# A change to a kernel

A Trainium2 kernel in raw Bass. Each change is traced through the code before it is run; then its result is given, and at the end why.

## The inputs

From the reference program:

~~~python
kernel_name = 'mk_sandwich_d1_jaxref_r2_cc0a2e'
_drawn_inputs = setup_inputs
def setup_inputs(seed: int=0):
    np.random.seed(seed)
    _w = jnp.asarray
    def _L0_attn_setup():
        import jax, jax.numpy as jnp
        import numpy as np
        B, S, D = (8, 1024, 512)
        key = jax.random.key(seed)
        x = jax.random.normal(key, (B, S, D), dtype=jnp.float32)
        return {'x': x}
    _L0_attn_in = _L0_attn_setup()
    def _L0_ffn_setup():
        import jax, jax.numpy as jnp
        import numpy as np
        NUM_EXPERTS = 8
        TOP_K = 2
        D_MODEL = 512
        EXPERT_CAP = 256
        B, S = (4, 1024)
        key = jax.random.key(seed)
        ks = jax.random.split(key, 4)
        scale = 1.0 / np.sqrt(D_MODEL)
        x = jax.random.normal(ks[0], (B, S, D_MODEL), dtype=jnp.float32)
        gate_w = jax.random.normal(ks[1], (D_MODEL, NUM_EXPERTS), dtype=jnp.float32) * scale
        w1 = jax.random.normal(ks[2], (NUM_EXPERTS, D_MODEL, EXPERT_CAP), dtype=jnp.float32) * scale
        b1 = jnp.zeros((NUM_EXPERTS, EXPERT_CAP), dtype=jnp.float32)
        w2 = jax.random.normal(ks[3], (NUM_EXPERTS, EXPERT_CAP, D_MODEL), dtype=jnp.float32) * (1.0 / np.sqrt(EXPERT_CAP))
        b2 = jnp.zeros((NUM_EXPERTS, D_MODEL), dtype=jnp.float32)
        return {'x': x, 'gate_w': gate_w, 'w1': w1, 'b1': b1, 'w2': w2, 'b2': b2}
    _L0_ffn_in = _L0_ffn_setup()
    _d = {'L0_attn_x': _L0_attn_in['x'], 'L0_ffn_gate_w': _L0_ffn_in['gate_w'], 'L0_ffn_w1': _L0_ffn_in['w1'], 'L0_ffn_b1': _L0_ffn_in['b1'], 'L0_ffn_w2': _L0_ffn_in['w2'], 'L0_ffn_b2': _L0_ffn_in['b2']}
    _x0 = _d['L0_attn_x']
    _d['L0_attn_x'] = jax.random.normal(jax.random.fold_in(jax.random.key(seed), 1), (8, 1024, 512), dtype=_x0.dtype)
    del _x0
    return _d
def setup_inputs(seed=0):
    import zlib
    import numpy as np
    out = dict(_drawn_inputs(seed))
    spreads = {'L0_ffn_b1': (0.0, 0.1), 'L0_ffn_b2': (0.0, 0.1)}
    factors = {}
    for name, (base, spread) in spreads.items():
        noise = np.random.default_rng([zlib.crc32(name.encode()), seed]).standard_normal(out[name].shape)
        drawn = base * np.exp(spread * noise) if base else spread * noise
        out[name] = jnp.asarray(drawn.astype(out[name].dtype))
    for name, factor in factors.items():
        out[name] = (out[name] * factor).astype(out[name].dtype)
    return out
~~~

## The kernel

This version passes the check below. Parts that the changes do not touch are left out, as marked.

~~~python
from contextlib import ExitStack
import numpy as np
import concourse.bass as bass
from concourse import mybir
F32 = mybir.dt.float32
F16 = mybir.dt.float16
U32 = mybir.dt.uint32
I32 = mybir.dt.int32
ALU = mybir.AluOpType
ACT = mybir.ActivationFunctionType
X = mybir.AxisListType.X
P = 128
SLOT = 256
EPS = 1e-5
PSCALE = 1024.0
WSCALE = 64.0
FAR = -1e30
def attention_then_experts(nc, x, gate_w, w1, b1, w2, b2, out):
    B, S, D = x.shape
    E, _, H = w1.shape
    T = S // P
    KD = D // P
    MH = H // P
    NTOK = B * S
    NT = B * T
    CAP = NTOK + SLOT
    G = 2 * NTOK // SLOT + E - 1
    ROW = D + 8
    HALF = 512
# ... lines 30 to 33 left out
    lists = nc.dram_tensor("slot_lists", (E * CAP + (E - 1) * SLOT, ROW), F32, kind="Internal").ap()
    acc = nc.dram_tensor("expert_sum", (NTOK + SLOT, D), F32, kind="Internal").ap()
    mid = nc.dram_tensor("after_attention", (NTOK, D), F32, kind="Internal").ap()
# ... lines 37 to 40 left out
    with ExitStack() as ctx:
        def sem(name):
            return ctx.enter_context(nc.semaphore(name))
        def sb(name, shape, dt, where=ctx):
            return where.enter_context(nc.sbuf_tensor(name, shape, dt))
        def bank(name, where=ctx, shape=(P, HALF)):
            return where.enter_context(nc.psum_tensor(name, list(shape), F32))
        ident = sb("ident", [P, P], F32)
        before = sb("before", [P, P], F16)
        ones = sb("ones", [P, P], F16)
        pow_exp = sb("pow_exp", [P, T], F32)
        rev = sb("rev", [P, E], F32)
        gate = sb("gate", [P, KD, E], F32)
        b1_col = sb("b1_col", [P, E * MH], F32)
        tok_w = sb("tok_w", [P, NT], F32)
        pad = sb("pad", [P, 2, ROW], F32)
        token = sb("token", [P, T], F32)
        carry = sb("carry", [P, E], F32)
        lg = sb("lg", [P, T, E], F32)
        lg2 = sb("lg2", [P, T, E], F32)
        lgd = sb("lgd", [P, T, E], F32)
        lge = sb("lge", [P, T, E], F32)
        eq = sb("eq", [P, T, E], F32)
        first = sb("first", [P, T, E], F32)
        second = sb("second", [P, T, E], F32)
        chosen = sb("chosen", [P, T, E], F16)
        gnum = sb("gnum", [P, T, E], F32)
        place = sb("place", [P, T, E], F32)
        place1 = sb("place1", [P, T, E], F32)
        place2 = sb("place2", [P, T, E], F32)
        top = sb("top", [P, 6, T], F32)
        slot_f = sb("slot_f", [P, T, 2], F32)
        slot = sb("slot", [P, 2, T, 2], U32)
# ... lines 74 to 102 left out
        tab_i2 = sb("tab_i2", [1, E], I32)
        tile_row = sb("tile_row", [1, G], I32)
        tile_e = sb("tile_e", [1, G], I32)
        QT = 4
        FB = 8
        EARLY = FB * QT
        assert EARLY <= (G - 3) // 2
# ... lines 110 to 179 left out
        ztr_done, zT_done, gate_done, lg_done = sem("ztr_done"), sem("zT_done"), sem("gate_done"), sem("lg_done")
        lgd_done, lge_done = sem("lgd_done"), sem("lge_done")
        route, chosen_done, rank_done, slot_done = sem("route"), sem("chosen_done"), sem("rank_done"), sem("slot_done")
        scat = [[sem(f"scat{i}_{t}") for t in range(T)] for i in range(2)]
        slot_f_done = sem("slot_f_done")
        pads_at, pads_out, tab_step, tab_done = sem("pads_at"), sem("pads_out"), sem("tab_step"), sem("tab_done")
        w_in = [sem(f"w_in{i}") for i in range(4)]
        whi_done, wlo_done, b_in = sem("whi_done"), sem("wlo_done"), sem("b_in")
# ... lines 188 to 200 left out
        NCONST = 11
        ROUTE = 19
        TAB = 9
        SH = SLOT // P
        STAGES = 2 * E
        SPLIT = STAGES // T
        assert SPLIT * T == STAGES and SPLIT == 2
        NF = NT // QT
        assert NF == 2 * FB
        def batches(eng, one):
            one(0, 0, 0)
            one(1, 0, 1)
            with eng.Fori(1, B // 2 - 1) as h:
                one(2 * h, h, 0)
                one(2 * h + 1, h, 1)
            one(B - 2, B // 2 - 1, 0)
            one(B - 1, B // 2 - 1, 1)
        def is_first(b):
            return isinstance(b, int) and b == 0
        def is_last(b):
            return isinstance(b, int) and b == B - 1
        Y_AHEAD = {2: (0, 1), 3: (2,), 4: (3,), 5: (4,), 6: (5,), 7: (6, 7)}
# ... lines 223 to 232 left out
        def _(sp):
# ... lines 234 to 247 left out
            def load_weights(i):
                if i >= 4:
                    sp.wait_ge(wlo_done, i - 3)
                e, second_w = i // 2, i % 2
                src = (w2[e].rearrange("(m p) d -> p m d", p=P) if second_w
                       else w1[e].rearrange("(k p) h -> p k h", p=P))
                sp.dma_start(stage[:, i % 4, :].rearrange("p (k h) -> p k h", k=MH if second_w else KD),
                             src).then_inc(w_in[i % 4], 16)
            def batch(b, h, par):
                last = is_last(b)
                if not (isinstance(b, int) and b >= B - 2):
                    sp.wait_ge(yT_done, T * (b + 1))
                    sp.wait_ge(ylo_done, T * (b + 1))
                    sp.dma_start(y[:, par, :, :], x_v[bass.ds(b + 2, 1)].rearrange("b p t d -> p (b t) d")
                                 ).then_inc(x_in[par], 16)
                if last:
                    sp.wait_ge(plo_done, NT)
                    sp.wait_ge(ylo_done, NT)
                    for i in range(2):
                        load_weights(i)
                for t in range(T):
                    m = T * b + t
                    sp.wait_ge(x1_done, m + 1)
                    sp.dma_start(mid_t[bass.ds(m, 1)].rearrange("n p d -> p (n d)"),
                                 x1[:, t % 2, :]).then_inc(mid_out[t % 2], 16)
                    if not (last and t >= T - 2):
                        sp.dma_start(xres[:, t % 2, :], xt_v[bass.ds(m + 2, 1)].rearrange("n p d -> p (n d)")
                                     ).then_inc(xres_in[t % 2], 16)
                    if last:
                        for i in range(SPLIT * t + 2, min(SPLIT * t + 4, STAGES)):
                            load_weights(i)
            batches(sp, batch)
            sp.wait_ge(pv_done, NT)
            for t in range(T):
                sp.wait_ge(scat[0][t], 32 * B // 2)
# ... lines 283 to 288 left out
            for i in range(2):
                sp.wait_ge(mid_out[i], 16 * NT // 2)
            for par in range(2):
                for t in range(T):
# ... lines 293 to 329 left out
        def _(pool):
# ... lines 331 to 340 left out
            pool.iota(token[:, :], pattern=[[P, T]], base=-S, channel_multiplier=1,
                      allow_small_or_imprecise_dtypes=True).then_inc(consts, 1)
            pool.iota(carry[:, :], pattern=[[CAP, E]], base=0, channel_multiplier=0,
                      allow_small_or_imprecise_dtypes=True).then_inc(consts, 1)
            pool.iota(rev[:, :], pattern=[[-1, E]], base=E, channel_multiplier=0,
                      allow_small_or_imprecise_dtypes=True).then_inc(consts, 1)
            pool.iota(pad[:, :, D:D + 1].bitcast(U32).rearrange("p s r -> p (s r)"), pattern=[[P, 2]], base=NTOK,
                      channel_multiplier=1).then_inc(consts, 1)
            pool.iota(tab["g"][:, :], pattern=[[1, G]], base=0, channel_multiplier=0,
                      allow_small_or_imprecise_dtypes=True).then_inc(tab_step, 1)
            def power(out, in_, wait, n, done):
                pool.wait_ge(wait, n)
                pool.tensor_tensor(out, in_, pow_exp[:, 0:in_.shape[1]], ALU.pow).then_inc(done, 1)
            def scatter(q, par, t):
                pool.wait_ge(slot_done, q + 1)
                pool.nop(nofuse=True)
                for k in range(2):
                    pool.indirect_dma_start(out=lists, in_=z[:, par, t, :], in_offset=None,
                                            out_offset=bass.IndirectOffsetOnAxis(ap=slot[:, par, t, k:k + 1], axis=0)
                                            ).then_inc(scat[par][t], 16)
            SEND = {2: (0,), 3: (1,), 4: (2, 3), 5: (4,), 6: (5, 6), 7: (7,)}
            def batch(b, h, par):
                for j in range(T):
                    if not is_first(b):
                        pool.wait_ge(pv_done, T * b)
                    pool.wait_ge(yhi_done, T * b + j + 1)
                    pool.tensor_tensor(y_lo[:, j, :], y[:, par, j, :], y_hi[:, par, j, :], ALU.subtract).then_inc(ylo_done, 1)
                if not is_last(b):
                    power(rstd_x[:, :], var_x[:, :], ln1_var, b + 2, ln1_rstd)
                for t in range(T):
                    m = T * b + t
                    power(rstd_c[:, t:t + 1], var_c[:, t:t + 1], c_var, m + 1, c_rstd)
                    if t:
                        power(rstd_z[:, t - 1:t], var_z[:, t - 1:t], z_var, m, z_rstd)
                    pool.wait_ge(ctxn_done, m + 1)
                    half_batch = T // 2
                    pool.wait_ge(xres_in[t % 2], 16 * (half_batch * b + t // 2 + 1))
                    if t >= 2 or not is_first(b):
                        pool.wait_ge(mid_out[t % 2], 16 * (half_batch * b + t // 2))
                        pool.wait_ge(z_done, m - 1)
                    pool.tensor_tensor(x1[:, t % 2, :], xres[:, t % 2, :], ctxn[:, t % 2, :], ALU.add).then_inc(x1_done, 1)
                    if t == T - 1:
                        power(rstd_z[:, t:t + 1], var_z[:, t:t + 1], z_var, m + 1, z_rstd)
                    if not is_first(b):
                        for u in SEND.get(t, ()):
                            scatter(b - 1, 1 - par, u)
            power(rstd_x[:, :], var_x[:, :], ln1_var, 1, ln1_rstd)
            batches(pool, batch)
            for t in range(T):
                scatter(B - 1, 1, t)
            def add_rows(g, par):
                pool.wait_ge(who_done, g + 1)
                for s in range(SH):
# ... lines 394 to 428 left out
        def _(act):
            def norm_x(q, par, t):
                act.wait_ge(ln1_off, q + 1)
                act.activation(y[:, par, t, :], y[:, par, t, :], ACT.Identity, bias=off_x[:, t:t + 1],
                               scale=rstd_x[:, t:t + 1]).then_inc(y_done, 1)
# ... lines 434 to 450 left out
            def copy_zT(q, t):
                act.wait_ge(ztr_done, T * q + t + 1)
                act.activation(zT[:, :], z_ps[:, :], ACT.Copy).then_inc(zT_done, 1)
            def copy_logits(q, t):
                act.wait_ge(gate_done, T * q + t + 1)
                if t == 0 and not is_first(q):
                    act.wait_ge(chosen_done, q)
                act.activation(lg[:, t, :], z_ps[:, 0:E], ACT.Copy).then_inc(lg_done, 1)
            def p_high(b, j):
                act.wait_ge(inv_done, T * b + j + 1)
                act.activation(p_hi[:, j, :], p32[:, j % 3, :], ACT.Copy, scale=pinv[:, j:j + 1]).then_inc(phi_done, 1)
            def weights_high(i):
                e, dst = i // 2, (w2_hi if i % 2 else w1_hi)
                act.wait_ge(w_in[i % 4], 16 * (i // 4 + 1))
                act.activation(dst[:, e, :], stage[:, i % 4, :], ACT.Copy, scale=WSCALE).then_inc(whi_done, 1)
            def router_exp(q):
                act.wait_ge(lgd_done, q + 1)
                act.activation(lge[:, :, :], lgd[:, :, :], ACT.Exp).then_inc(lge_done, 1)
            def tail(q, h, par, j):
                if j < 3:
                    copy_zT(q, T - 3 + j)
                    copy_logits(q, T - 3 + j)
                if j == 0:
                    norm_z(q, h, par, T - 1)
            def batch(b, h, par):
# ... lines 476 to 495 left out
                AHEAD = 4
# ... lines 497 to 499 left out
                for t in range(1, T + 1):
# ... lines 501 to 512 left out
                            norm_x(b + 1, 1 - par, t - 1 + AHEAD)
                        y_high(b + 1, 1 - par, t - 1)
                    else:
                        for i in range(SPLIT * (t - 1), SPLIT * t):
                            weights_high(i)
            for t in range(T):
                norm_x(0, 0, t)
            for t in range(T):
                yT_high(0, t)
                y_high(0, 0, t)
            batches(act, batch)
            for j in range(T):
                tail(B - 1, B // 2 - 1, 1, j)
            router_exp(B - 1)
            act.wait_ge(b_in, 32)
            act.wait_ge(tab_done, 1)
            def slots_high(g, par):
# ... lines 530 to 569 left out
        def _(dve):
# ... lines 571 to 613 left out
            def row_sum(b, j):
                n = T * b + j
                dve.wait_ge(exp_done, n + 1)
                dve.tensor_scalar(psum_sc[:, j:j + 1], psum_row[:, j:j + 1], 1.0 / PSCALE, None, ALU.mult).then_inc(sum_done, 1)
                dve.wait_ge(sum_done, n + 1)
                dve.reciprocal(pinv[:, j:j + 1], psum_sc[:, j:j + 1]).then_inc(inv_done, 1)
            def p_low(b, j):
                dve.wait_ge(phi_done, T * b + j + 1)
                dve.scalar_tensor_tensor(p_lo[:, j, :], p32[:, j % 3, :], pinv[:, j:j + 1], p_hi[:, j, :],
                                         ALU.mult, ALU.subtract).then_inc(plo_done, 1)
            def weights_low(i):
                e, lo, hi = i // 2, (w2_lo if i % 2 else w1_lo), (w2_hi if i % 2 else w1_hi)
                dve.wait_ge(whi_done, i + 1)
                dve.scalar_tensor_tensor(lo[:, e, :], stage[:, i % 4, :], WSCALE, hi[:, e, :],
                                         ALU.mult, ALU.subtract).then_inc(wlo_done, 1)
            def wide(col):
                return col.unsqueeze(2).broadcast_to([P, T, E])
            def across(row):
                return row.unsqueeze(1).broadcast_to([P, T, E])
            def router(q, par, part):
                base = ROUTE * q
                flat = "p t e -> p (t e)"
                if part == 0:
                    dve.wait_ge(lg_done, T * (q + 1))
                    dve.tensor_reduce(top[:, 0, :], lg[:, :, :], X, ALU.max).then_inc(route, 1)
                    dve.wait_ge(route, base + 1)
                    dve.tensor_tensor(lgd[:, :, :], lg[:, :, :], wide(top[:, 0, :]), ALU.subtract).then_inc(lgd_done, 1)
                    dve.tensor_tensor(eq[:, :, :], lg[:, :, :], wide(top[:, 0, :]), ALU.is_equal).then_inc(route, 1)
                    dve.wait_ge(route, base + 2)
                    dve.tensor_tensor(gnum[:, :, :], eq[:, :, :], across(rev[:, :]), ALU.mult).then_inc(route, 1)
                    dve.wait_ge(route, base + 3)
                    dve.tensor_reduce(top[:, 1, :], gnum[:, :, :], X, ALU.max).then_inc(route, 1)
                    dve.wait_ge(route, base + 4)
                    dve.tensor_tensor(first[:, :, :], across(rev[:, :]), wide(top[:, 1, :]), ALU.is_equal).then_inc(route, 1)
                    dve.wait_ge(route, base + 5)
                    dve.scalar_tensor_tensor(lg2[:, :, :].rearrange(flat), first[:, :, :].rearrange(flat), FAR,
                                             lg[:, :, :].rearrange(flat), ALU.mult, ALU.add).then_inc(route, 1)
                    dve.wait_ge(route, base + 6)
                    dve.tensor_reduce(top[:, 2, :], lg2[:, :, :], X, ALU.max).then_inc(route, 1)
                    dve.wait_ge(route, base + 7)
                    dve.tensor_tensor(eq[:, :, :], lg2[:, :, :], wide(top[:, 2, :]), ALU.is_equal).then_inc(route, 1)
                    dve.wait_ge(route, base + 8)
                    dve.tensor_tensor(gnum[:, :, :], eq[:, :, :], across(rev[:, :]), ALU.mult).then_inc(route, 1)
                    dve.wait_ge(route, base + 9)
                    dve.tensor_reduce(top[:, 3, :], gnum[:, :, :], X, ALU.max).then_inc(route, 1)
                    dve.wait_ge(route, base + 10)
                    dve.tensor_tensor(second[:, :, :], across(rev[:, :]), wide(top[:, 3, :]), ALU.is_equal).then_inc(route, 1)
                    dve.wait_ge(route, base + 11)
                    dve.tensor_tensor(chosen[:, :, :], first[:, :, :], second[:, :, :], ALU.add).then_inc(chosen_done, 1)
                if part == 1:
                    dve.wait_ge(lge_done, q + 1)
                    dve.wait_ge(chosen_done, q + 1)
                    dve.tensor_tensor(gnum[:, :, :], chosen[:, :, :], lge[:, :, :], ALU.mult).then_inc(route, 1)
                    dve.tensor_reduce(top[:, 4, :], lge[:, :, :], X, ALU.add).then_inc(route, 1)
                    dve.wait_ge(route, base + 13)
                    dve.tensor_reduce(top[:, 5, :], gnum[:, :, :], X, ALU.add).then_inc(route, 1)
                    dve.reciprocal(top[:, 0, :], top[:, 4, :]).then_inc(route, 1)
                    dve.wait_ge(route, base + 15)
                    dve.tensor_tensor(tok_w[:, bass.ds(T * q, T)], top[:, 5, :], top[:, 0, :], ALU.mult).then_inc(route, 1)
                if part == 2:
                    dve.wait_ge(rank_done, q + 1)
                    dve.tensor_tensor(place[:, :, :], z_ps[:, 0:T * E].rearrange("p (t e) -> p t e", e=E),
                                      across(carry[:, :]), ALU.add).then_inc(route, 1)
                    dve.wait_ge(route, base + 17)
                    dve.tensor_tensor(carry[:, :], carry[:, :], z_ps[:, T * E:T * E + E], ALU.add).then_inc(route, 1)
                    dve.tensor_tensor(place1[:, :, :], place[:, :, :], first[:, :, :], ALU.mult)
                    dve.tensor_tensor(place2[:, :, :], place[:, :, :], second[:, :, :], ALU.mult)
                    dve.tensor_scalar(token[:, :], token[:, :], float(S), None, ALU.add).then_inc(route, 1)
                    dve.wait_ge(route, base + 19)
                    dve.tensor_reduce(slot_f[:, :, 0], place1[:, :, :], X, ALU.add)
                    dve.tensor_reduce(slot_f[:, :, 1], place2[:, :, :], X, ALU.add).then_inc(slot_f_done, 1)
                    dve.tensor_copy(z[:, par, :, D:D + 1].bitcast(U32), token[:, :].unsqueeze(2))
                    dve.wait_ge(slot_f_done, q + 1)
                    dve.tensor_copy(slot[:, par, :, :], slot_f[:, :, :]).then_inc(slot_done, 1)
            def z_offset(b, t):
                offset(mv_z, rstd_z, off_z, z_rstd, z_off, t, T * b + t)
            def batch(b, h, par):
                next_h = h + par
                if not is_first(b):
                    z_step(T * b - 1, T - 1)
                    z_offset(b - 1, T - 1)
                for j in range(T):
                    n = T * b + j
                    dve.wait_ge(s_done, n + 1)
                    dve.tensor_reduce(neg_max[:, j:j + 1], s_ps[j % 2][:, :], X, ALU.max, negate=True).then_inc(max_done, 1)
                    if j:
                        row_sum(b, j - 1)
                    if j >= 2:
                        p_low(b, j - 2)
                    if not is_last(b):
                        if j < 2:
                            ln1_stat(b + 1, next_h, 1 - par, range(j * T // 2, (j + 1) * T // 2))
                        if j == 2:
                            ln1_moments(b + 1)
                        if j == 5:
                            ln1_offset(b + 1)
                row_sum(b, T - 1)
                p_low(b, T - 2)
                p_low(b, T - 1)
                if not is_first(b):
                    router(b - 1, 1 - par, 0)
                for t in range(1, T + 1):
                    c_step(T * b + t - 1, t - 1)
                    if t >= 2:
                        z_step(T * b + t - 2, t - 2)
                    if not is_last(b):
                        for u in Y_AHEAD.get(t, ()):
                            yT_low(b + 1, u)
                    offset(mv_c, rstd_c, off_c, c_rstd, c_off, t - 1, T * b + t - 1)
                    if t >= 2:
                        z_offset(b, t - 2)
                    if t <= 2 and not is_first(b):
                        router(b - 1, 1 - par, t)
                    if is_last(b):
                        for i in range(SPLIT * (t - 1), SPLIT * t):
                            weights_low(i)
            ln1_stat(0, 0, 0, range(T))
            ln1_moments(0)
            ln1_offset(0)
            for t in range(T):
# ... lines 734 to 736 left out
            z_step(NT - 1, T - 1)
            z_offset(B - 1, T - 1)
            for part in range(3):
                router(B - 1, 1, part)
            lists_at = tab["cnt"]
            dve.wait_ge(slot_done, B)
            dve.tensor_copy(pad_row[:, :], carry[0:1, :]).then_inc(pads_at, 1)
            dve.scalar_tensor_tensor(lists_at[:, :], rev[0:1, :], float(CAP), carry[0:1, :],
                                     ALU.mult, ALU.add).then_inc(tab_step, 1)
            dve.wait_ge(tab_step, 2)
            dve.tensor_scalar(tab_i[:, :], lists_at[:, :], float(SLOT - 1 - E * CAP), None, ALU.add).then_inc(tab_step, 1)
            dve.wait_ge(tab_step, 3)
            dve.tensor_scalar(tab_i2[:, :], tab_i[:, :], SLOT.bit_length() - 1, None, ALU.logical_shift_right).then_inc(tab_step, 1)
            dve.wait_ge(tab_step, 4)
            dve.tensor_copy(tab["tiles"][:, :], tab_i2[:, :]).then_inc(tab_step, 1)
            dve.wait_ge(tab_step, 5)
            dve.tensor_tensor_scan(tab["end"][:, :], tab["ones"][:, :], tab["tiles"][:, :], 0.0, ALU.mult, ALU.add).then_inc(tab_step, 1)
            dve.wait_ge(tab_step, 6)
            dve.tensor_tensor(tab_big[:, :, :], tab["g"][:, :].unsqueeze(2).broadcast_to([1, G, E]),
# ... lines 756 to 758 left out
            dve.tensor_tensor(tab_big2[:, :, :], tab_big[:, :, :],
                              tab["tiles"][:, :].unsqueeze(1).broadcast_to([1, G, E]), ALU.mult).then_inc(tab_step, 1)
            dve.wait_ge(tab_step, 8)
            dve.tensor_reduce(tab_k[:, :], tab_big2[:, :, :], X, ALU.add).then_inc(tab_step, 1)
            dve.wait_ge(tab_step, 9)
            dve.tensor_tensor(tab_r[:, :], tab["g"][:, :], tab_k[:, :], ALU.subtract).then_inc(tab_step, 1)
            dve.tensor_scalar(tab_c[:, :], tab_e[:, :], float(CAP), None, ALU.mult).then_inc(tab_step, 1)
            dve.wait_ge(tab_step, 11)
            dve.scalar_tensor_tensor(tile_row[:, :], tab_r[:, :], float(SLOT), tab_c[:, :], ALU.mult, ALU.add)
            dve.tensor_scalar(tile_e[:, :], tab_e[:, :], float(E - 1), None, ALU.min).then_inc(tab_done, 1)
            dve.wait_ge(b_in, 32)
            dve.wait_ge(tab_done, 1)
            def slots_low(g, par):
                for c in range(2):
                    dve.wait_ge(shi_done, 2 * g + c + 1)
                    cols = slice(c * HALF, (c + 1) * HALF)
                    dve.tensor_tensor(s_lo[:, par, cols], tr_ps[c][:, :], s_hi[:, par, cols], ALU.subtract).then_inc(slo_done, 1)
                dve.tensor_copy(who_all[:, bass.ds(SH * g, SH)].unsqueeze(2), zin[:, par, :, D:D + 1].bitcast(U32)).then_inc(who_in, 1)
            def split_hidden(g, par):
                dve.wait_ge(gelu_done, MH * (g + 1))
# ... lines 779 to 837 left out
        def _(pe):
# ... lines 839 to 845 left out
                for k in range(KD):
                    last = pe.transpose(yt_ps[t % 2][:, k * P:(k + 1) * P], y[:, par, t, k * P:(k + 1) * P], ident[:, :])
                last.then_inc(yT_done, 1)
            def scores(b, j, between):
                n = T * b + j
                if j == 0:
                    pe.wait_ge(yT_lo_done, T * (b + 1))
                if not isinstance(n, int) or n >= 2:
                    pe.wait_ge(exp_done, n - 1)
                row = s_ps[j % 2]
                mine = slice(j * P, (j + 1) * P)
                chunks = [(max(j * P, c * HALF), (c + 1) * HALF) for c in range(2) if (c + 1) * HALF > j * P]
                for c, (lo, hi) in enumerate(chunks):
                    if c == len(chunks) - 1:
                        between()
                    for k in range(KD):
                        for i, (l, r) in enumerate(((yT_hi, yT_hi), (yT_hi, yT_lo), (yT_lo, yT_hi))):
                            last = pe.matmul(row[:, lo:hi], l[:, k, mine], r[:, k, lo:hi],
                                             start=(k == 0 and i == 0), stop=(k == KD - 1 and i == 2))
                if j:
                    pe.wait_ge(above_done, (T - 1) * b + j)
                for i in range(j):
                    last = pe.transpose(row[:, i * P:(i + 1) * P],
                                        above[i][:, (j - i - 1) * P:(j - i) * P], ident[:, :])
                last.then_inc(s_done, 1)
            def context(b, par, t, js):
                m = T * b + t
                if 0 in js and (not isinstance(m, int) or m >= 2):
                    pe.wait_ge(ctxn_done, m - 1)
                rows = slice(t * P, (t + 1) * P)
                for j in js:
                    if t < 2:
                        pe.wait_ge(plo_done, T * b + j + 1)
                        pe.wait_ge(ylo_done, T * b + j + 1)
                    for i, (l, r) in enumerate(((p_hi, y_hi[:, par]), (p_hi, y_lo), (p_lo, y_hi[:, par]))):
                        last = pe.matmul(c_ps[t % 2][:, :], l[:, j, rows], r[:, j, :],
                                         start=(j == 0 and i == 0), stop=(j == T - 1 and i == 2))
                if T - 1 in js:
                    last.then_inc(pv_done, 1)
            def transpose_z(q, par, t):
                m = T * q + t
                pe.wait_ge(z_done, m + 1)
                if not isinstance(m, int) or m:
                    pe.wait_ge(lg_done, m)
                if t == 0 and not is_first(q):
                    pe.wait_ge(slot_done, q)
                for k in range(KD):
                    last = pe.transpose(z_ps[:, k * P:(k + 1) * P], z[:, par, t, k * P:(k + 1) * P], ident[:, :])
                last.then_inc(ztr_done, 1)
            def logits(q, t):
                pe.wait_ge(zT_done, T * q + t + 1)
                for k in range(KD):
                    last = pe.matmul(z_ps[:, 0:E], zT[:, k * P:(k + 1) * P], gate[:, k, :],
                                     start=(k == 0), stop=(k == KD - 1))
                last.then_inc(gate_done, 1)
            def ranks(q):
                pe.wait_ge(lg_done, T * (q + 1))
                pe.wait_ge(chosen_done, q + 1)
                flat = chosen[:, :, :].rearrange("p t e -> p (t e)")
                W = T * E
                pe.matmul(z_ps[:, 0:W], before[:, :], flat, start=True, stop=False, skip_group_check=True)
                for s in range(1, T):
                    pe.matmul(z_ps[:, s * E:W], ones[:, :], flat[:, 0:W - s * E], start=False,
                              stop=(s == T - 1), skip_group_check=True)
                for s in range(T):
                    last = pe.matmul(z_ps[:, W:W + E], ones[:, :], flat[:, s * E:(s + 1) * E],
                                     start=(s == 0), stop=(s == T - 1), skip_group_check=True)
                last.then_inc(rank_done, 1)
            def batch(b, h, par):
                for j in range(T):
                    late = not is_first(b) and j < 3
                    scores(b, j, (lambda: transpose_z(b - 1, 1 - par, T - 3 + j)) if late else (lambda: None))
                    if late:
                        logits(b - 1, T - 3 + j)
                context(b, par, 0, range(T - 1))
                context(b, par, 1, range(T // 2))
                context(b, par, 0, [T - 1])
                context(b, par, 1, range(T // 2, T))
                if not is_first(b):
                    ranks(b - 1)
                for t in range(2, T):
                    if not is_last(b):
                        for u in Y_AHEAD[t]:
                            transpose_y(b + 1, 1 - par, u)
                    context(b, par, t, range(T // 2))
                    if t >= 3:
                        transpose_z(b, par, t - 3)
                    context(b, par, t, range(T // 2, T))
                    if t >= 3:
                        logits(b, t - 3)
# ... lines 936 to 938 left out
            for t in range(T):
                transpose_y(0, 0, t)
            batches(pe, batch)
            for t in range(T - 3, T):
                transpose_z(B - 1, 1, t)
                logits(B - 1, t)
            ranks(B - 1)
            pe.wait_ge(wlo_done, STAGES)
            pe.wait_ge(tab_done, 1)
            pe.wait_ge(rank_done, B)
            pe.wait_ge(slot_done, B)
            def transpose_slots(g, par):
                odd = g % 2 if isinstance(g, int) else par
                count = (g // 2 + 1) * 16 if isinstance(g, int) else 8 * (g - par) + 16
# ... lines 953 to 1001 left out
_INS = ["L0_attn_x", "L0_ffn_gate_w", "L0_ffn_w1", "L0_ffn_b1", "L0_ffn_w2", "L0_ffn_b2"]
def kernel(**inputs):
# ... lines 1004 to 1008 left out
    for name in _INS:
        a = _np.ascontiguousarray(inputs[name])
        arrays[f"in_{name}"] = a
        args.append(nc.dram_tensor(f"in_{name}", a.shape, mybir.dt.from_np(a.dtype), kind="ExternalInput").ap())
    result = nc.dram_tensor("out_0", inputs["L0_attn_x"].shape, F32, kind="ExternalOutput").ap()
# ... lines 1014 to 1017 left out
~~~

## The check

Each version is built for the chip and then run in the instruction-level simulator with its race detector on. The run must end, and the outputs must be finite and agree with the reference within bounds. A version can fail by a data race, a semaphore race, a deadlock, NaN or inf, wrong values, a read of memory that it has not written, or a refusal by the build. The simulator fills memory that was never written with NaN and refuses most reads of bytes that still belong to an earlier tile. The race detector takes semaphore waits and drains, with what follows from them, as order. Queue order serves between TensorE's matmuls and transposes, except in the row-tile case below; on another engine it does not order a compute instruction's write after an earlier compute instruction's read, whatever the distance. It also counts as data races, when nothing orders them, two engines on one PSUM bank and 32-partition quadrant, reads included; two matmuls from different row tiles of one tiling mode into one bank and quadrant; and two Pool instructions in which different Q7 cores both read or both write the same 16 partitions, the cores being counted from each operand's start partition. A wait on an engine's compute instruction covers its earlier compute instructions. Most reads of SBUF or PSUM bytes last written under another tensor's name are refused, padding included.

## Change 1, to the kernel above

~~~diff
--- before.py
+++ after.py
@@ -103,6 +103,7 @@
         tab_i2 = sb("tab_i2", [1, E], I32)
         tile_row = sb("tile_row", [1, G], I32)
         tile_e = sb("tile_e", [1, G], I32)
+        CUT = T // 2
         QT = 4
         FB = 8
         EARLY = FB * QT
@@ -181,7 +182,7 @@
         lgd_done, lge_done = sem("lgd_done"), sem("lge_done")
         route, chosen_done, rank_done, slot_done = sem("route"), sem("chosen_done"), sem("rank_done"), sem("slot_done")
         scat = [[sem(f"scat{i}_{t}") for t in range(T)] for i in range(2)]
-        slot_f_done = sem("slot_f_done")
+        slot_f_done, token_done = sem("slot_f_done"), sem("token_done")
         pads_at, pads_out, tab_step, tab_done = sem("pads_at"), sem("pads_out"), sem("tab_step"), sem("tab_done")
         w_in = [sem(f"w_in{i}") for i in range(4)]
         whi_done, wlo_done, b_in = sem("whi_done"), sem("wlo_done"), sem("b_in")
@@ -203,8 +204,10 @@
         TAB = 9
         SH = SLOT // P
         STAGES = 2 * E
-        SPLIT = STAGES // T
-        assert SPLIT * T == STAGES and SPLIT == 2
+        SPLIT = 2
+        UNDER = 6
+        def split_under(t):
+            return range(SPLIT * (t - 1), SPLIT * t) if t <= UNDER else ()
         NF = NT // QT
         assert NF == 2 * FB
         def batches(eng, one):
@@ -263,19 +266,19 @@
                 if last:
                     sp.wait_ge(plo_done, NT)
                     sp.wait_ge(ylo_done, NT)
-                    for i in range(2):
+                    for i in range(4):
                         load_weights(i)
                 for t in range(T):
                     m = T * b + t
+                    if last and t:
+                        for i in range(SPLIT * t + 2, min(SPLIT * t + 4, STAGES)):
+                            load_weights(i)
                     sp.wait_ge(x1_done, m + 1)
                     sp.dma_start(mid_t[bass.ds(m, 1)].rearrange("n p d -> p (n d)"),
                                  x1[:, t % 2, :]).then_inc(mid_out[t % 2], 16)
                     if not (last and t >= T - 2):
                         sp.dma_start(xres[:, t % 2, :], xt_v[bass.ds(m + 2, 1)].rearrange("n p d -> p (n d)")
                                      ).then_inc(xres_in[t % 2], 16)
-                    if last:
-                        for i in range(SPLIT * t + 2, min(SPLIT * t + 4, STAGES)):
-                            load_weights(i)
             batches(sp, batch)
             sp.wait_ge(pv_done, NT)
             for t in range(T):
@@ -351,8 +354,8 @@
             def power(out, in_, wait, n, done):
                 pool.wait_ge(wait, n)
                 pool.tensor_tensor(out, in_, pow_exp[:, 0:in_.shape[1]], ALU.pow).then_inc(done, 1)
-            def scatter(q, par, t):
-                pool.wait_ge(slot_done, q + 1)
+            def scatter(n, par, t):
+                pool.wait_ge(slot_done, n + 1)
                 pool.nop(nofuse=True)
                 for k in range(2):
                     pool.indirect_dma_start(out=lists, in_=z[:, par, t, :], in_offset=None,
@@ -387,7 +390,7 @@
             power(rstd_x[:, :], var_x[:, :], ln1_var, 1, ln1_rstd)
             batches(pool, batch)
             for t in range(T):
-                scatter(B - 1, 1, t)
+                scatter(B - 1 if t < CUT else B, 1, t)
             def add_rows(g, par):
                 pool.wait_ge(who_done, g + 1)
                 for s in range(SH):
@@ -463,9 +466,9 @@
                 e, dst = i // 2, (w2_hi if i % 2 else w1_hi)
                 act.wait_ge(w_in[i % 4], 16 * (i // 4 + 1))
                 act.activation(dst[:, e, :], stage[:, i % 4, :], ACT.Copy, scale=WSCALE).then_inc(whi_done, 1)
-            def router_exp(q):
-                act.wait_ge(lgd_done, q + 1)
-                act.activation(lge[:, :, :], lgd[:, :, :], ACT.Exp).then_inc(lge_done, 1)
+            def router_exp(n, lo=0, hi=T):
+                act.wait_ge(lgd_done, n + 1)
+                act.activation(lge[:, lo:hi, :], lgd[:, lo:hi, :], ACT.Exp).then_inc(lge_done, 1)
             def tail(q, h, par, j):
                 if j < 3:
                     copy_zT(q, T - 3 + j)
@@ -513,8 +516,10 @@
                             norm_x(b + 1, 1 - par, t - 1 + AHEAD)
                         y_high(b + 1, 1 - par, t - 1)
                     else:
-                        for i in range(SPLIT * (t - 1), SPLIT * t):
+                        for i in split_under(t):
                             weights_high(i)
+                        if t == T - 1:
+                            router_exp(B - 1, 0, CUT)
             for t in range(T):
                 norm_x(0, 0, t)
             for t in range(T):
@@ -523,7 +528,9 @@
             batches(act, batch)
             for j in range(T):
                 tail(B - 1, B // 2 - 1, 1, j)
-            router_exp(B - 1)
+            router_exp(B, CUT, T)
+            for i in range(SPLIT * UNDER, STAGES):
+                weights_high(i)
             act.wait_ge(b_in, 32)
             act.wait_ge(tab_done, 1)
             def slots_high(g, par):
@@ -627,64 +634,70 @@
                 dve.scalar_tensor_tensor(lo[:, e, :], stage[:, i % 4, :], WSCALE, hi[:, e, :],
                                          ALU.mult, ALU.subtract).then_inc(wlo_done, 1)
             def wide(col):
-                return col.unsqueeze(2).broadcast_to([P, T, E])
-            def across(row):
-                return row.unsqueeze(1).broadcast_to([P, T, E])
-            def router(q, par, part):
-                base = ROUTE * q
+                return col.unsqueeze(2).broadcast_to([P, col.shape[1], E])
+            def across(row, tiles):
+                return row.unsqueeze(1).broadcast_to([P, tiles, E])
+            def router(q, par, part, n=None, lo=0, hi=T):
+                n = q if n is None else n
+                base = ROUTE * n
+                tiles = slice(lo, hi)
+                W = (hi - lo) * E
                 flat = "p t e -> p (t e)"
                 if part == 0:
-                    dve.wait_ge(lg_done, T * (q + 1))
-                    dve.tensor_reduce(top[:, 0, :], lg[:, :, :], X, ALU.max).then_inc(route, 1)
+                    dve.wait_ge(lg_done, T * q + hi)
+                    dve.tensor_reduce(top[:, 0, tiles], lg[:, tiles, :], X, ALU.max).then_inc(route, 1)
                     dve.wait_ge(route, base + 1)
-                    dve.tensor_tensor(lgd[:, :, :], lg[:, :, :], wide(top[:, 0, :]), ALU.subtract).then_inc(lgd_done, 1)
-                    dve.tensor_tensor(eq[:, :, :], lg[:, :, :], wide(top[:, 0, :]), ALU.is_equal).then_inc(route, 1)
+                    dve.tensor_tensor(lgd[:, tiles, :], lg[:, tiles, :], wide(top[:, 0, tiles]), ALU.subtract).then_inc(lgd_done, 1)
+                    dve.tensor_tensor(eq[:, tiles, :], lg[:, tiles, :], wide(top[:, 0, tiles]), ALU.is_equal).then_inc(route, 1)
                     dve.wait_ge(route, base + 2)
-                    dve.tensor_tensor(gnum[:, :, :], eq[:, :, :], across(rev[:, :]), ALU.mult).then_inc(route, 1)
+                    dve.tensor_tensor(gnum[:, tiles, :], eq[:, tiles, :], across(rev[:, :], hi - lo), ALU.mult).then_inc(route, 1)
                     dve.wait_ge(route, base + 3)
-                    dve.tensor_reduce(top[:, 1, :], gnum[:, :, :], X, ALU.max).then_inc(route, 1)
+                    dve.tensor_reduce(top[:, 1, tiles], gnum[:, tiles, :], X, ALU.max).then_inc(route, 1)
                     dve.wait_ge(route, base + 4)
-                    dve.tensor_tensor(first[:, :, :], across(rev[:, :]), wide(top[:, 1, :]), ALU.is_equal).then_inc(route, 1)
+                    dve.tensor_tensor(first[:, tiles, :], across(rev[:, :], hi - lo), wide(top[:, 1, tiles]), ALU.is_equal).then_inc(route, 1)
                     dve.wait_ge(route, base + 5)
-                    dve.scalar_tensor_tensor(lg2[:, :, :].rearrange(flat), first[:, :, :].rearrange(flat), FAR,
-                                             lg[:, :, :].rearrange(flat), ALU.mult, ALU.add).then_inc(route, 1)
+                    dve.scalar_tensor_tensor(lg2[:, tiles, :].rearrange(flat), first[:, tiles, :].rearrange(flat), FAR,
+                                             lg[:, tiles, :].rearrange(flat), ALU.mult, ALU.add).then_inc(route, 1)
                     dve.wait_ge(route, base + 6)
-                    dve.tensor_reduce(top[:, 2, :], lg2[:, :, :], X, ALU.max).then_inc(route, 1)
+                    dve.tensor_reduce(top[:, 2, tiles], lg2[:, tiles, :], X, ALU.max).then_inc(route, 1)
                     dve.wait_ge(route, base + 7)
-                    dve.tensor_tensor(eq[:, :, :], lg2[:, :, :], wide(top[:, 2, :]), ALU.is_equal).then_inc(route, 1)
+                    dve.tensor_tensor(eq[:, tiles, :], lg2[:, tiles, :], wide(top[:, 2, tiles]), ALU.is_equal).then_inc(route, 1)
                     dve.wait_ge(route, base + 8)
-                    dve.tensor_tensor(gnum[:, :, :], eq[:, :, :], across(rev[:, :]), ALU.mult).then_inc(route, 1)
+                    dve.tensor_tensor(gnum[:, tiles, :], eq[:, tiles, :], across(rev[:, :], hi - lo), ALU.mult).then_inc(route, 1)
                     dve.wait_ge(route, base + 9)
-                    dve.tensor_reduce(top[:, 3, :], gnum[:, :, :], X, ALU.max).then_inc(route, 1)
+                    dve.tensor_reduce(top[:, 3, tiles], gnum[:, tiles, :], X, ALU.max).then_inc(route, 1)
                     dve.wait_ge(route, base + 10)
-                    dve.tensor_tensor(second[:, :, :], across(rev[:, :]), wide(top[:, 3, :]), ALU.is_equal).then_inc(route, 1)
+                    dve.tensor_tensor(second[:, tiles, :], across(rev[:, :], hi - lo), wide(top[:, 3, tiles]), ALU.is_equal).then_inc(route, 1)
                     dve.wait_ge(route, base + 11)
-                    dve.tensor_tensor(chosen[:, :, :], first[:, :, :], second[:, :, :], ALU.add).then_inc(chosen_done, 1)
+                    dve.tensor_tensor(chosen[:, tiles, :], first[:, tiles, :], second[:, tiles, :], ALU.add).then_inc(chosen_done, 1)
                 if part == 1:
-                    dve.wait_ge(lge_done, q + 1)
-                    dve.wait_ge(chosen_done, q + 1)
-                    dve.tensor_tensor(gnum[:, :, :], chosen[:, :, :], lge[:, :, :], ALU.mult).then_inc(route, 1)
-                    dve.tensor_reduce(top[:, 4, :], lge[:, :, :], X, ALU.add).then_inc(route, 1)
+                    dve.wait_ge(lge_done, n + 1)
+                    dve.wait_ge(chosen_done, n + 1)
+                    dve.tensor_tensor(gnum[:, tiles, :], chosen[:, tiles, :], lge[:, tiles, :], ALU.mult).then_inc(route, 1)
+                    dve.tensor_reduce(top[:, 4, tiles], lge[:, tiles, :], X, ALU.add).then_inc(route, 1)
                     dve.wait_ge(route, base + 13)
-                    dve.tensor_reduce(top[:, 5, :], gnum[:, :, :], X, ALU.add).then_inc(route, 1)
-                    dve.reciprocal(top[:, 0, :], top[:, 4, :]).then_inc(route, 1)
+                    dve.tensor_reduce(top[:, 5, tiles], gnum[:, tiles, :], X, ALU.add).then_inc(route, 1)
+                    dve.reciprocal(top[:, 0, tiles], top[:, 4, tiles]).then_inc(route, 1)
                     dve.wait_ge(route, base + 15)
-                    dve.tensor_tensor(tok_w[:, bass.ds(T * q, T)], top[:, 5, :], top[:, 0, :], ALU.mult).then_inc(route, 1)
+                    dve.tensor_tensor(tok_w[:, bass.ds(T * q + lo, hi - lo)], top[:, 5, tiles], top[:, 0, tiles], ALU.mult).then_inc(route, 1)
                 if part == 2:
-                    dve.wait_ge(rank_done, q + 1)
-                    dve.tensor_tensor(place[:, :, :], z_ps[:, 0:T * E].rearrange("p (t e) -> p t e", e=E),
-                                      across(carry[:, :]), ALU.add).then_inc(route, 1)
+                    dve.wait_ge(rank_done, n + 1)
+                    dve.tensor_tensor(place[:, tiles, :], z_ps[:, 0:W].rearrange("p (t e) -> p t e", e=E),
+                                      across(carry[:, :], hi - lo), ALU.add).then_inc(route, 1)
                     dve.wait_ge(route, base + 17)
-                    dve.tensor_tensor(carry[:, :], carry[:, :], z_ps[:, T * E:T * E + E], ALU.add).then_inc(route, 1)
-                    dve.tensor_tensor(place1[:, :, :], place[:, :, :], first[:, :, :], ALU.mult)
-                    dve.tensor_tensor(place2[:, :, :], place[:, :, :], second[:, :, :], ALU.mult)
-                    dve.tensor_scalar(token[:, :], token[:, :], float(S), None, ALU.add).then_inc(route, 1)
+                    dve.tensor_tensor(carry[:, :], carry[:, :], z_ps[:, W:W + E], ALU.add).then_inc(route, 1)
+                    if lo == 0:
+                        dve.tensor_scalar(token[:, :], token[:, :], float(S), None, ALU.add).then_inc(token_done, 1)
+                    dve.tensor_tensor(place1[:, tiles, :], place[:, tiles, :], first[:, tiles, :], ALU.mult)
+                    dve.tensor_tensor(place2[:, tiles, :], place[:, tiles, :], second[:, tiles, :], ALU.mult).then_inc(route, 1)
                     dve.wait_ge(route, base + 19)
-                    dve.tensor_reduce(slot_f[:, :, 0], place1[:, :, :], X, ALU.add)
-                    dve.tensor_reduce(slot_f[:, :, 1], place2[:, :, :], X, ALU.add).then_inc(slot_f_done, 1)
-                    dve.tensor_copy(z[:, par, :, D:D + 1].bitcast(U32), token[:, :].unsqueeze(2))
-                    dve.wait_ge(slot_f_done, q + 1)
-                    dve.tensor_copy(slot[:, par, :, :], slot_f[:, :, :]).then_inc(slot_done, 1)
+                    dve.tensor_reduce(slot_f[:, tiles, 0], place1[:, tiles, :], X, ALU.add)
+                    dve.tensor_reduce(slot_f[:, tiles, 1], place2[:, tiles, :], X, ALU.add).then_inc(slot_f_done, 1)
+                    if lo == 0:
+                        dve.wait_ge(token_done, q + 1)
+                        dve.tensor_copy(z[:, par, :, D:D + 1].bitcast(U32), token[:, :].unsqueeze(2))
+                    dve.wait_ge(slot_f_done, n + 1)
+                    dve.tensor_copy(slot[:, par, tiles, :], slot_f[:, tiles, :]).then_inc(slot_done, 1)
             def z_offset(b, t):
                 offset(mv_z, rstd_z, off_z, z_rstd, z_off, t, T * b + t)
             def batch(b, h, par):
@@ -725,8 +738,13 @@
                     if t <= 2 and not is_first(b):
                         router(b - 1, 1 - par, t)
                     if is_last(b):
-                        for i in range(SPLIT * (t - 1), SPLIT * t):
+                        for i in split_under(t):
                             weights_low(i)
+                        if t == T - 1:
+                            router(b, par, 0, B - 1, 0, CUT)
+                            router(b, par, 1, B - 1, 0, CUT)
+                        if t == T:
+                            router(b, par, 2, B - 1, 0, CUT)
             ln1_stat(0, 0, 0, range(T))
             ln1_moments(0)
             ln1_offset(0)
@@ -737,9 +755,9 @@
             z_step(NT - 1, T - 1)
             z_offset(B - 1, T - 1)
             for part in range(3):
-                router(B - 1, 1, part)
+                router(B - 1, 1, part, B, CUT, T)
             lists_at = tab["cnt"]
-            dve.wait_ge(slot_done, B)
+            dve.wait_ge(slot_done, B + 1)
             dve.tensor_copy(pad_row[:, :], carry[0:1, :]).then_inc(pads_at, 1)
             dve.scalar_tensor_tensor(lists_at[:, :], rev[0:1, :], float(CAP), carry[0:1, :],
                                      ALU.mult, ALU.add).then_inc(tab_step, 1)
@@ -766,6 +784,8 @@
             dve.wait_ge(tab_step, 11)
             dve.scalar_tensor_tensor(tile_row[:, :], tab_r[:, :], float(SLOT), tab_c[:, :], ALU.mult, ALU.add)
             dve.tensor_scalar(tile_e[:, :], tab_e[:, :], float(E - 1), None, ALU.min).then_inc(tab_done, 1)
+            for i in range(SPLIT * UNDER, STAGES):
+                weights_low(i)
             dve.wait_ge(b_in, 32)
             dve.wait_ge(tab_done, 1)
             def slots_low(g, par):
@@ -846,7 +866,7 @@
                 for k in range(KD):
                     last = pe.transpose(yt_ps[t % 2][:, k * P:(k + 1) * P], y[:, par, t, k * P:(k + 1) * P], ident[:, :])
                 last.then_inc(yT_done, 1)
-            def scores(b, j, between):
+            def scores(b, j, between, fill):
                 n = T * b + j
                 if j == 0:
                     pe.wait_ge(yT_lo_done, T * (b + 1))
@@ -862,6 +882,7 @@
                         for i, (l, r) in enumerate(((yT_hi, yT_hi), (yT_hi, yT_lo), (yT_lo, yT_hi))):
                             last = pe.matmul(row[:, lo:hi], l[:, k, mine], r[:, k, lo:hi],
                                              start=(k == 0 and i == 0), stop=(k == KD - 1 and i == 2))
+                fill()
                 if j:
                     pe.wait_ge(above_done, (T - 1) * b + j)
                 for i in range(j):
@@ -898,31 +919,33 @@
                     last = pe.matmul(z_ps[:, 0:E], zT[:, k * P:(k + 1) * P], gate[:, k, :],
                                      start=(k == 0), stop=(k == KD - 1))
                 last.then_inc(gate_done, 1)
-            def ranks(q):
-                pe.wait_ge(lg_done, T * (q + 1))
-                pe.wait_ge(chosen_done, q + 1)
-                flat = chosen[:, :, :].rearrange("p t e -> p (t e)")
-                W = T * E
+            def ranks(n, taken, lo=0, hi=T):
+                pe.wait_ge(lg_done, taken)
+                pe.wait_ge(chosen_done, n + 1)
+                flat = chosen[:, lo:hi, :].rearrange("p t e -> p (t e)")
+                tiles, W = hi - lo, (hi - lo) * E
                 pe.matmul(z_ps[:, 0:W], before[:, :], flat, start=True, stop=False, skip_group_check=True)
-                for s in range(1, T):
+                for s in range(1, tiles):
                     pe.matmul(z_ps[:, s * E:W], ones[:, :], flat[:, 0:W - s * E], start=False,
-                              stop=(s == T - 1), skip_group_check=True)
-                for s in range(T):
+                              stop=(s == tiles - 1), skip_group_check=True)
+                for s in range(tiles):
                     last = pe.matmul(z_ps[:, W:W + E], ones[:, :], flat[:, s * E:(s + 1) * E],
-                                     start=(s == 0), stop=(s == T - 1), skip_group_check=True)
+                                     start=(s == 0), stop=(s == tiles - 1), skip_group_check=True)
                 last.then_inc(rank_done, 1)
+            FILL = {5: (0,), 6: (1,), 7: (2, 3)}
             def batch(b, h, par):
                 for j in range(T):
                     late = not is_first(b) and j < 3
-                    scores(b, j, (lambda: transpose_z(b - 1, 1 - par, T - 3 + j)) if late else (lambda: None))
+                    scores(b, j, (lambda: transpose_z(b - 1, 1 - par, T - 3 + j)) if late else (lambda: None),
+                           lambda: context(b, par, 0, FILL.get(j, ())))
                     if late:
                         logits(b - 1, T - 3 + j)
-                context(b, par, 0, range(T - 1))
-                context(b, par, 1, range(T // 2))
-                context(b, par, 0, [T - 1])
-                context(b, par, 1, range(T // 2, T))
+                context(b, par, 0, [4])
+                context(b, par, 1, range(5))
+                context(b, par, 0, range(5, T))
+                context(b, par, 1, range(5, T))
                 if not is_first(b):
-                    ranks(b - 1)
+                    ranks(b - 1, T * b)
                 for t in range(2, T):
                     if not is_last(b):
                         for u in Y_AHEAD[t]:
@@ -939,14 +962,16 @@
             for t in range(T):
                 transpose_y(0, 0, t)
             batches(pe, batch)
+            ranks(B - 1, NT - 3, 0, CUT)
+            pe.wait_ge(slot_done, B)
             for t in range(T - 3, T):
                 transpose_z(B - 1, 1, t)
                 logits(B - 1, t)
-            ranks(B - 1)
+            ranks(B, NT, CUT, T)
             pe.wait_ge(wlo_done, STAGES)
             pe.wait_ge(tab_done, 1)
-            pe.wait_ge(rank_done, B)
-            pe.wait_ge(slot_done, B)
+            pe.wait_ge(rank_done, B + 1)
+            pe.wait_ge(slot_done, B + 1)
             def transpose_slots(g, par):
                 odd = g % 2 if isinstance(g, int) else par
                 count = (g // 2 + 1) * 16 if isinstance(g, int) else 8 * (g - par) + 16
~~~

### Trace

1. The diff, in order:
   - CUT=4 and semaphore `token_done` are new.
   - SPLIT=2, UNDER=6, `split_under`.
   - SP loads 4 stages first, then two per t=1..6 before the `x1_done` wait.
   - Pool `scatter` takes a call number. The last scatters use B-1 for t<4, else B.
   - ACT `router_exp` takes a tile range. It runs at t=7 of the last batch for tiles 0..3 and after the tails for 4..7. Stages 12..15 move behind it.
   - DVE `router` takes `n, lo, hi`. The token add moves and signals `token_done`. The token copy into z runs only at lo==0. Half calls sit at t=7 and t=8 of the last batch. `weights_low` 12..15 move after the table.
   - PE `scores` gains `fill` (context 0, blocks 0..3, into c_ps[0]). `ranks` takes a range and runs twice at the end, in z_ps.
   - Final waits become B+1.

2. Weights. Loads number 4 + 6*2 = 16. At SP t=1, stages 4,5 need `wlo_done` 1 and 2, which DVE t=1 gives. At t=6, stages 14,15 need 11 and 12, which DVE t=6 gives (range(10,12)). At t=7 range(16,16) is empty. Could SP, now blocked ahead of its mid store, starve DVE t? DVE t runs z_step(t-2), which needs x1 of tile t-2. Its xres load was issued at SP step t-4, so no cycle. Stage slot 0 for i=12 waits w_in[0]>=64, its fourth load. Where `stage` sits in memory is left out.

3. Route counts. Part 0 gives 11, part 1 five (12..16), part 2 place 17, carry 18, place2 19. The total stays 19. The wait for base+19 is an increment on place2, which covers place1 as an earlier instruction. With n=B-1 then B, bases are 19(B-1) and 19B, contiguous. `token_done` rises once per q, since the second half skips lo==0. The wait for q+1=B is met by the first half.

4. PE fill. At j=5 context(0,(0,)) needs plo for block 0, issued at DVE j=2. At j=6 block 1 needs DVE j=3. At j=7 blocks 2,3 need DVE j=5, which needs s_done of row 5, already finished on PE. For other j, js is empty, so neither wait nor increment runs. Blocks 0..3, then 4, then 5..7 cover tile 0. Tile 1 gets 0..4 and 5..7. start is on j=0 and stop on j=7; pv_done is still incremented tile 0 first. The reuse of c_ps[0] waits for ctxn_done m-1 when block 0 is in js. The y_lo reads wait for ylo_done. This closes, apart from ACT's p_high placement, which is left out.

5. z_ps in the tail. ranks(B-1, NT-3, 0, 4) uses W=32 and columns 32:40. lg_done NT-3 means the logits of tile 4 have been copied by ACT, so the bank is free. DVE reads it, then slot_done B; PE waits for slot_done B before transposing tile 5. ACT's copy_zT follows ztr_done. The second ranks waits for lg_done NT and chosen_done B+1. Within `ranks`, the second group's start clears bits of the bank, as the Trainium skill's PSUM page describes, but the first group is already complete by then, so nothing is lost.

6. Does DVE block a needed engine? Part 0 at t=7 waits for lg_done 8(B-1)+4. PE issues logits 3 at its t=6. ACT must copy tile 3 before its router_exp at t=7; those lines are left out, though the tail begins at tile 5, so ACT copies tiles 0..4 in its batch. Part 2 at t=8 needs tile 4 copied. ACT's c and z offsets at t=8 come from DVE lines before part 2. No printed cycle appears.

7. Half slices. DVE part 0 reads lg 0..3 while ACT writes lg 4..7: disjoint. lge 0..3 is written after lgd_done B, which comes after DVE's reads for B-2. chosen is rewritten after rank_done of B-2. slot[:,1,0:4,:] is rewritten while scatters of batch B-3 once read it as offsets. The DVE text has no scat wait, so the order must arrive through ACT's norm_z of tiles 0..3, which lie ahead of the logits awaited. That leans on norm_z, whose body is left out.

8. The token copy: `dve.tensor_copy(z[:, par, :, D:D + 1].bitcast(U32), ...)` still spans all eight tiles but now runs at t=8 of the last batch with lo==0. Who still reads z[:,1,7,D]? In batch B-2, at t=7, Pool issues `scatter(B - 3, 1, 7)`: two indirect DMAs with `in_=z[:, par, t, :]`, the full ROW of 520 columns, column 512 included. Their completion shows in scat[1][7].

9. Does anything order those DMA reads before the new copy? Printed waits on scat: SP's, after its batches. Pool, DVE and PE batch bodies as printed have none. Before the change the copy came after rank_done with lg_done T*B, so after norm_z of every tile, including tile 7; norm_z rewrites z[:,1,7,0:D] and so is the natural holder of the scat wait, with h among its arguments. After the change the copy follows rank_done B, for which PE waited only for lg_done NT-3. norm_z of tile 7 is in `tail(..., 0)`, after ACT's batches, and after copy_zT of tile 5, which itself needs slot_done B, signalled after the copy. So norm_z(7) is necessarily later than the copy.

10. Could another order serve? Pool program order only covers issuing the scatter; the Trainium skill's DMA page states that the order is the completion semaphore, and that DMAs on one queue are not ordered against one another in completion. Waiting on scat[1][t] for t<=4 says nothing of scat[1][7], whose scatters Pool issues after theirs. An earlier norm_z that waits for all eight tiles would close it; its body is left out, but separate per-tile semaphores and calls per tile give no sign of that. Tile 6 is in doubt too: its norm_z may fall after ACT's tile 4 copy.

11. Remaining: the final scatters for t>=4 wait for slot_done B+1, after the second half. The carry chain runs first half then second half, so ranks stay in token order. lists_at waits for B+1. All close.

12. Ranking. Counts, deadlocks, PSUM use and values close on the printed lines. The open fault is the all-tile token copy against batch B-3's scatter reads of tile 7 (perhaps 6), for which the change removed the path through norm_z(7). The value at stake would rarely go wrong in time, since a whole batch lies between, but for this pair the detector takes only waits and drains, with what follows from them, as order. Expected: a data race on z, unless the unseen norm_z waits for all tiles early.

Verdict before the run: it fails with a data race (chance of passing: 30 in 100).

### Result

The version failed with a data race.

~~~text
RaceCondition: Single-core race (core 0)
WRITE(z) without proper synchronization with prior op READ(z) that updates scat1_6 to 96, but this WRITE only waited on scat1_6 >= 64. The prior op is SDMA packets on SWDGE queue 0 (qPoolDynamic) engines 0,1,2,3,4,5,6,7,8,9,10,11,12,13,14,15 (#93 on engine 0).
Prior Instruction I-1654 :  PL DMACopy out=[dt.float32@slot_lists_set:[[520, 69376], [1, 520]]] in=[dt.float32@z_set+7280:[[8320, 128], [1, 520]], dt.uint32@slot_set+29:[[32, 128], [1, 1]], R[Pool_last_index_1652]] queue=qPoolDynamic mode=Copy oob_is_err=True cce_op=AluOpType.bypass single_packet=False ant_dge_precooked=False  update:S[scat1_6]+=16
Current Instruction I-5485 : DVE TensorCopy wait:S[token_done]>=8 out=[dt.uint32@z_set+4672:[[8320, 128], [520, 8]]] in=[dt.float32@token_set:[[8, 128], [1, 8]]] 
~~~

## Trying a fix

Steps 8 to 10 already found this fault. I-5485 is the token copy (`token_done` >= 8, eight tiles from z+4672), and I-1654 is the read of z+7280, tile 6 of batch B-3, ending at `scat1_6` 96. The repair must split the copy by `tiles`, leaving tiles 4 to 7 until the second half.

~~~diff
--- before.py
+++ after.py
@@ -694,7 +694,6 @@
                     dve.tensor_reduce(slot_f[:, tiles, 0], place1[:, tiles, :], X, ALU.add)
                     dve.tensor_reduce(slot_f[:, tiles, 1], place2[:, tiles, :], X, ALU.add).then_inc(slot_f_done, 1)
-                    if lo == 0:
-                        dve.wait_ge(token_done, q + 1)
-                        dve.tensor_copy(z[:, par, :, D:D + 1].bitcast(U32), token[:, :].unsqueeze(2))
+                    dve.wait_ge(token_done, q + 1)
+                    dve.tensor_copy(z[:, par, tiles, D:D + 1].bitcast(U32), token[:, tiles].unsqueeze(2))
                     dve.wait_ge(slot_f_done, n + 1)
                     dve.tensor_copy(slot[:, par, tiles, :], slot_f[:, tiles, :]).then_inc(slot_done, 1)
~~~

The first copy follows logits through tile 4, hence the likely `scat` waits in `norm_z` for tiles 0 to 3. The second follows `lg_done` NT, hence all eight. Each copy precedes the `slot_done` increment its scatters await. `token_done` still rises once per batch, so both halves wait for B, already reached. The main remaining risk is a hidden race in left-out lines, such as buffers sharing memory with `stage` or reused while weight stages 12 to 15 are pending. Chance of passing: 80 in 100.

The patched version passed the check.

The pass confirms that the split copy closes the race; it was not run on a chip. It cures the fault and gives up no part of the change; tiles 4 to 7 get their token numbers in the second half. "The repair must split the copy" is too strong: DVE waits on `scat[1][t]` for the late tiles at 96 would also order it. The forecast's `scat` waits in `norm_z` are a guess, marked likely, at left-out lines.

## Why change 1 failed

The deciding rule rests on the check's terms and the Trainium skill's DMA page: a compute engine's write is ordered after a DMA's earlier read only by waits and drains, with what follows from them, such as a wait, its own or one it follows, that implies that DMA's full completion count. Before the change the copy followed `rank_done`, given after `lg_done` T*B, hence after ACT's work on every tile, with the scat wait likely in `norm_z`, whose body is not printed. The late DMA could read a batch-7 token number on a chip; the long gap makes that unlikely.

The trace in hindsight. The verdict before the run was right. Steps 8 and 9 decided it, and they hold: the token copy still spans eight tiles, while `lg_done` NT-3 no longer covers the last ones.

Step 9 argued the gap for tile 7 from the printed `tail`, and step 10 left tile 6 "in doubt too". The result settles tile 6. Whether tile 7 races is not reported separately, but the same copy covers it and the printed order puts its `norm_z` after the copy.

Steps 7, 9 and 10 rested on the left-out `norm_z` for the place of the scat wait. The slot rewrite that step 7 examined stands unchanged in the patched version, so it was no fault under this check. Steps 4 and 6 also leaned on left-out ACT lines.

To carry over. When a pass over tiles is split so that its first half runs earlier, check that each write in that half covers only that half's tiles. For any wider write, trace whether the weaker wait still implies completion of the earlier accesses to the remaining tiles, DMA reads included.
